# Reordered start of attention for the last image across all engines, with its first pooled-value spread moved from GpSimd to VectorE

A Trainium2 kernel in raw Bass, reviewed for correctness before it was run.

## The reference

~~~python
import numpy as np
import jax
import jax.numpy as jnp
def _softmax(x, axis=-1):
    return jax.nn.softmax(x, axis=axis)
def _gelu(x):
    return jax.nn.gelu(x, approximate=True)
def _silu(x):
    return jax.nn.silu(x)
def _sigmoid(x):
    return jax.nn.sigmoid(x)
def _layernorm(x, axis=-1, eps=1e-5):
    m = jnp.mean(x, axis=axis, keepdims=True)
    v = jnp.var(x, axis=axis, keepdims=True)
    return (x - m) / jnp.sqrt(v + eps)
def _scatter_add(tgt, idx, src, axis=0):
    return tgt.at[idx].add(src)
def _segment_sum(src, seg, n):
    return jax.ops.segment_sum(src, seg, n)
kernel_name = 'mk_conv_preact_d2_conv_nchw256_49dd4a'
def setup_inputs(seed: int = 0):
    np.random.seed(seed)
    _w = jnp.asarray
    def _rec_inputs():
        import jax
        import jax.numpy as jnp
        _gk = jax.random.key(seed)
        x = -0.0002023 + 1 * jax.random.normal(jax.random.fold_in(_gk, 1), (8, 256, 56, 56), jnp.float32)
        return x
    x = _rec_inputs()
    def _L0_conv_setup():
        import jax, jax.numpy as jnp
        import numpy as np
        KH, KW = (3, 3)
        PAD = 1
        STRIDE = 1
        IN_CH, OUT_CH = (256, 256)
        SPARSITY = 0.9
        key = jax.random.key(seed)
        kx, kw, km = jax.random.split(key, 3)
        x = jax.random.normal(kx, (8, IN_CH, 56, 56), dtype=jnp.float32)
        in_feats = IN_CH * KH * KW
        w_dense = jax.random.normal(kw, (OUT_CH, in_feats), dtype=jnp.float32) * 0.05
        mask = (jax.random.uniform(km, (OUT_CH, in_feats)) > SPARSITY).astype(jnp.float32)
        weight = w_dense * mask
        return {'x': x, 'weight': weight}
    _L0_conv_all = _L0_conv_setup()
    _L0_conv_in = {k: v for k, v in _L0_conv_all.items() if k in ('weight', )}
    del _L0_conv_all
    def _L1_conv_setup():
        import jax, jax.numpy as jnp
        from jax import lax
        import numpy as np
        WS = 4
        DIM = 8
        HEADS = 32
        TOT = 256
        CIN = 256
        COUT = 256
        NS = 1
        BN_EPS = 1e-05
        def _avg_pool5(x):
            s = lax.reduce_window(x, 0.0, lax.add, (1, 1, 5, 5), (1, 1, 1, 1), [(0, 0), (0, 0), (2, 2), (2, 2)])
            return s / 25.0
        key = jax.random.key(seed)
        k0, k1, k2 = jax.random.split(key, 3)
        B, H, W = (4, 192, 192)
        x = jax.random.normal(k0, (B, CIN, H, W), jnp.float32)
        qkv_w = jax.random.normal(k1, (3 * TOT, CIN), jnp.float32) * 0.02
        proj_w = jax.random.normal(k2, (COUT, TOT * (1 + NS)), jnp.float32) * 0.02
        bn_gamma = jnp.ones((COUT,), jnp.float32)
        bn_beta = jnp.zeros((COUT,), jnp.float32)
        bn_mean = jnp.zeros((COUT,), jnp.float32)
        bn_var = jnp.ones((COUT,), jnp.float32)
        return {'x': x, 'qkv_w': qkv_w, 'proj_w': proj_w, 'bn_gamma': bn_gamma, 'bn_beta': bn_beta, 'bn_mean': bn_mean, 'bn_var': bn_var}
    _L1_conv_all = _L1_conv_setup()
    _L1_conv_in = {k: v for k, v in _L1_conv_all.items() if k in ('qkv_w', 'proj_w', 'bn_gamma', 'bn_beta', 'bn_mean', 'bn_var', )}
    del _L1_conv_all
    return {
        "x": x,
        "L0_conv_weight": _L0_conv_in["weight"],
        "L1_conv_qkv_w": _L1_conv_in["qkv_w"],
        "L1_conv_proj_w": _L1_conv_in["proj_w"],
        "L1_conv_bn_gamma": _L1_conv_in["bn_gamma"],
        "L1_conv_bn_beta": _L1_conv_in["bn_beta"],
        "L1_conv_bn_mean": _L1_conv_in["bn_mean"],
        "L1_conv_bn_var": _L1_conv_in["bn_var"],
    }
def reference(x, L0_conv_weight, L1_conv_qkv_w, L1_conv_proj_w, L1_conv_bn_gamma, L1_conv_bn_beta, L1_conv_bn_mean, L1_conv_bn_var):
    import jax
    import jax.numpy as jnp
    def _L0_conv_ref(x, weight):
        import jax, jax.numpy as jnp
        import numpy as np
        KH, KW = (3, 3)
        PAD = 1
        STRIDE = 1
        IN_CH, OUT_CH = (256, 256)
        SPARSITY = 0.9
        patches = jax.lax.conv_general_dilated_patches(x, filter_shape=(KH, KW), window_strides=(STRIDE, STRIDE), padding=((PAD, PAD), (PAD, PAD)))
        B, F, Ho, Wo = patches.shape
        out = jnp.einsum('of,bfp->bop', weight, patches.reshape(B, F, Ho * Wo))
        return out.reshape(B, weight.shape[0], Ho, Wo)
    def _L1_conv_ref(x, qkv_w, proj_w, bn_gamma, bn_beta, bn_mean, bn_var):
        import jax, jax.numpy as jnp
        from jax import lax
        import numpy as np
        WS = 4
        DIM = 8
        HEADS = 32
        TOT = 256
        CIN = 256
        COUT = 256
        NS = 1
        BN_EPS = 1e-05
        def _avg_pool5(x):
            s = lax.reduce_window(x, 0.0, lax.add, (1, 1, 5, 5), (1, 1, 1, 1), [(0, 0), (0, 0), (2, 2), (2, 2)])
            return s / 25.0
        B, C, H, W = x.shape
        ws = WS
        Hn, Wn = (H // ws, W // ws)
        xw = x.reshape(B, C, Hn, ws, Wn, ws).transpose(0, 2, 4, 1, 3, 5)
        xw = xw.reshape(-1, C, ws, ws)
        N = xw.shape[0]
        qkv = jnp.einsum('nchw,oc->nohw', xw, qkv_w)
        pooled = _avg_pool5(qkv)
        msq = jnp.concatenate([qkv, pooled], axis=1)
        msq = msq.reshape(N, -1, 3 * DIM, ws * ws).transpose(0, 1, 3, 2)
        q = jax.nn.relu(msq[..., :DIM])
        k = jax.nn.relu(msq[..., DIM:2 * DIM])
        v = msq[..., 2 * DIM:]
        v = jnp.pad(v, ((0, 0), (0, 0), (0, 0), (0, 1)), constant_values=1.0)
        kv = jnp.einsum('ngld,nglm->ngdm', k, v)
        out = jnp.einsum('ngld,ngdm->nglm', q, kv)
        out = out[..., :-1] / (out[..., -1:] + 1e-15)
        out = out.transpose(0, 1, 3, 2).reshape(N, -1, ws, ws)
        Cw = out.shape[1]
        out = out.reshape(B, Hn, Wn, Cw, ws, ws).transpose(0, 3, 1, 4, 2, 5)
        out = out.reshape(B, Cw, H, W)
        y = jnp.einsum('nchw,oc->nohw', out, proj_w)
        inv = bn_gamma / jnp.sqrt(bn_var + BN_EPS)
        y = y * inv[None, :, None, None] + (bn_beta - bn_mean * inv)[None, :, None, None]
        return y
    def _gn(v, G=32, eps=1e-5):
        B_, C_, H_, W_ = v.shape
        g = v.reshape(B_, G, C_ // G, H_, W_)
        m = jnp.mean(g, axis=(2, 3, 4), keepdims=True)
        s = jnp.var(g, axis=(2, 3, 4), keepdims=True)
        return ((g - m) / jnp.sqrt(s + eps)).reshape(v.shape)
    def _ln_c(v, eps=1e-6):
        m = jnp.mean(v, axis=1, keepdims=True)
        s = jnp.var(v, axis=1, keepdims=True)
        return (v - m) / jnp.sqrt(s + eps)
    def _ln_t(v, eps=1e-5):
        m = jnp.mean(v, axis=-1, keepdims=True)
        s = jnp.var(v, axis=-1, keepdims=True)
        return (v - m) / jnp.sqrt(s + eps)
    def _to_tokens(v):
        B_, C_, H_, W_ = v.shape
        return v.reshape(B_, C_, H_ * W_).transpose(0, 2, 1)
    def _from_tokens(t, like):
        B_, C_, H_, W_ = like.shape
        return t.transpose(0, 2, 1).reshape(B_, C_, H_, W_)
    x = x + _L0_conv_ref(_gn(x), L0_conv_weight)
    x = x + _L1_conv_ref(_gn(x), L1_conv_qkv_w, L1_conv_proj_w, L1_conv_bn_gamma, L1_conv_bn_beta, L1_conv_bn_mean, L1_conv_bn_var)
    return x
_drawn_inputs = setup_inputs
def setup_inputs(seed=0):
    import zlib
    import numpy as np
    out = dict(_drawn_inputs(seed))
    spreads = {'L1_conv_bn_gamma': (1.0, 0.6),
     'L1_conv_bn_beta': (0.0, 0.1),
     'L1_conv_bn_mean': (0.0, 0.1),
     'L1_conv_bn_var': (1.0, 0.6)}
    factors = {}
    for name, (base, spread) in spreads.items():
        noise = np.random.default_rng([zlib.crc32(name.encode()), seed]).standard_normal(out[name].shape)
        drawn = base * np.exp(spread * noise) if base else spread * noise
        out[name] = jnp.asarray(drawn.astype(out[name].dtype))
    for name, factor in factors.items():
        out[name] = (out[name] * factor).astype(out[name].dtype)
    return out
~~~

## The kernel before

This version passed the check below.

Parts that the change does not touch are left out, as marked.

~~~python
import numpy as np
import concourse.bass as bass
from concourse import mybir
from contextlib import ExitStack
F32 = mybir.dt.float32
F32R = mybir.dt.float32r
ALU = mybir.AluOpType
ACT = mybir.ActivationFunctionType
AXIS = mybir.AxisListType
B, C, H, W = 8, 256, 56, 56
P = 128
KT = C // P
MT = C // P
HW = H * W
TAPS = 3
PADW = W + 2
PRODUCTS = (1, 2, 0, 3)
FIRST_PRODUCTS = (0, 3, 1, 2)
TAP_SCALE = (1.0, 0.5, 0.5, 1.0)
PARTS = ((0, 0), (0, 1), (1, 0))
PAIRS = W // 2
CONV_H = 14
CONV_CHUNKS = H // CONV_H
CONV_IN = CONV_H + 2
CONV_N = CONV_H * PAIRS
CONV_D = KT * CONV_IN * PAIRS
CONV_STEPS = CONV_CHUNKS * len(PRODUCTS)
ALL_STEPS = B * CONV_STEPS
XP_STEPS = 2 * CONV_CHUNKS - 1
TAPS_K = KT * TAPS * C
WS = 4
TOK = WS * WS
WIN_PER_ROW = W // WS
ROWS = H // WS
ROW_TOK = WIN_PER_ROW * TOK
NWIN = 8
TT = NWIN * TOK
WINDOWS = ROWS * WIN_PER_ROW
TILES = -(-WINDOWS // NWIN)
CHUNKS = 7
CHUNK = HW // CHUNKS
FIRST_PARTS = ((0, 4), (4, CHUNKS))
DIM = 8
G = 2 * C // P
QUADS = P // 32
HEADS_Q = 32 // DIM
PLACES = 4
QW = HEADS_Q * (DIM + 1)
HEADS_B = G * HEADS_Q
SLOTS = NWIN + 1
GN_GROUP = C // 32
GN_EPS = 1e-5
BN_EPS = 1e-5
DEN_EPS = 1e-15
POOL_SCALE = 1.0 / 25.0
HEAD_ROWS = ROWS - 2
HEAD = HEAD_ROWS * ROW_TOK
DMA = 16
SET_UP = 5
WARM_GROUP_NORM, WARM_FIRST_TILE, WARM_TILE, WARM_START = 4, 16, 12, 22
CONSTS = 10
BANK_Q = 0
BANK_KV = 1
BANK_O = 2
BANK_A = 4
BANK_G = 2
BANK_IDLE = 3
BANK_C = ((4, 5), (6, 7))
def conv_bank(v, mt):
    c, kk = v // len(PRODUCTS) % CONV_CHUNKS, v % len(PRODUCTS)
    if v < CONV_STEPS:
        return BANK_C[kk % 2][mt]
    if (c, kk) == (0, len(PRODUCTS) - 1):
        return (BANK_O, BANK_Q)[mt]
    if (c, kk) == (1, 0):
        return (BANK_KV, BANK_C[0][1])[mt]
    return BANK_C[kk % 2][mt]
def product_of(v):
    return (FIRST_PRODUCTS if v < len(PRODUCTS) else PRODUCTS)[v % len(PRODUCTS)]
def tile_units(t):
    return 2 if (t + 1) * NWIN <= WINDOWS else 1
def parts_of_tile(t):
    first, end = t * NWIN, min((t + 1) * NWIN, WINDOWS)
# ... lines 84 to 88 left out
STATS_AT = {(1 + (i + 1) // 4, (i + 1) % 4): i for i in range(CHUNKS)}
PAIRS_Q = -(-TILES // 2)
LOOPED = TILES - 5
FIRST_LOOPED = 1
SLOT_LEAD, SLOT_FIRST, SLOT_LOOP, SLOT_OUT = 160, 68, 80, (68, 44)
# ... lines 94 to 97 left out
def build(nc, x, w_conv, w_q, w_kv, w_proj, bn, gavg, pool_m, ident, hmask, vinit, out):
    ctx = ExitStack()
    with ctx:
        def sb(name, shape, dtype=F32):
            return ctx.enter_context(nc.sbuf_tensor(name, shape, dtype))
        def sem(name):
            return ctx.enter_context(nc.semaphore(name))
# ... lines 105 to 112 left out
        hm = sb("hm", [P, HEADS_Q])
        hm4 = sb("hm4", [P, PLACES * QW])
        vwin = sb("vwin", [TT, NWIN])
        vmask = sb("vmask", [TT, PLACES])
        vpraw = sb("vpraw", [TT, C])
        qmask = sb("qmask", [P, 2])
        qmaskp = sb("qmaskp", [P, 2])
# ... lines 120 to 140 left out
        kr = sb("kr", [TT, 2, 2 * C])
        ve = sb("ve", [TT, 2, PLACES, 2, C // DIM * (DIM + 1)])
        kvm = sb("kvm", [P, 2, 2, 2 * PLACES * QW])
        den = sb("den", [TT, 2, 2 * HEADS_B])
        rcp = sb("rcp", [TT, 2, 2 * HEADS_B])
# ... lines 146 to 148 left out
        ps = ctx.enter_context(nc.psum_tensor("ps", [P, 8, 512], F32))
# ... lines 150 to 177 left out
        v_ready = sem("v_ready")
        vp_raw = sem("vp_raw")
        q_ready = sem("q_ready")
        qraw_ready = sem("qraw_ready")
# ... lines 182 to 212 left out
        qsum_ready = sem("qsum_ready")
        vp_ready = sem("vp_ready")
        out_ready = sem("out_ready")
        block = ctx.enter_context(nc.Block())
# ... lines 217 to 257 left out
        def _(pe):
            def keep_warm(n, bank=BANK_IDLE):
                for _ in range(n):
                    nc.tensor.matmul(ps[:, bank, :], wkv[:, 0, 0, 0:P], wkv[:, 0, 0, :], start=True, stop=True)
# ... lines 262 to 287 left out
            def keys_values(n, e):
# ... lines 289 to 293 left out
                last.then_inc(kv_done, 1)
            def q_of_pair(tokens=2 * TT):
                for mt in range(MT):
                    for i, (part_w, part_x) in enumerate(PARTS):
# ... lines 298 to 310 left out
            def keys_times_values(h, e, units):
                for gg in range(2):
                    for r in range(units):
                        for q in range(QUADS):
                            k0 = h * C + gg * P + 32 * q
                            v0 = (gg * QUADS + q) * QW
                            last = nc.tensor.matmul(
                                ps[32 * q:32 * q + 32, BANK_A + 2 * h + r, gg * PLACES * QW:(gg + 1) * PLACES * QW],
                                kr[64 * r:64 * r + 64, e, k0:k0 + 32],
                                ve[64 * r:64 * r + 64, e, :, h, v0:v0 + QW], start=True, stop=True)
                last.then_inc(ktv_done, 1)
            def attend(e, units):
                for u in range(units):
                    for g in range(G):
                        for r in range(2):
                            for c in range(4):
                                w = 4 * u + c
                                k0 = ((g % 2) * PLACES + c) * QW
                                last = nc.tensor.matmul(
                                    ps[32 * c:32 * c + 32, BANK_O + r, (u * G + g) * QW:(u * G + g + 1) * QW],
# ... lines 331 to 349 left out
            def tile(T, pair, e, s=None, v=None):
# ... lines 351 to 358 left out
                if is_tile(2):
                    pe.wait_ge(xh_low, n3)
                    pe.wait_ge(vp_raw, n2)
                    keys_values(n3, e)
                if s == 0 and v is not None:
# ... lines 364 to 371 left out
                if is_tile(1):
# ... lines 373 to 375 left out
                    pe.wait_ge(w_loaded, DMA)
                    pe.wait_ge(vp_ready, n2)
                    keys_times_values(1, 1 - e, units(1))
                if half and s == 0:
                    pe.wait_ge(qraw_ready, pairs - 1)
                    product(*half)
                if e == 0:
                    if is_tile(2) and s != 0:
                        if is_tile(3):
                            pe.wait_ge(xh_low, n4)
                        pe.wait_ge(y_ready, n0)
                        q_of_pair(2 * TT if is_tile(3) else TT // 2)
                elif is_tile(-1):
                    pe.wait_ge(qraw_ready, pairs)
# ... lines 390 to 403 left out
                if s == 0:
# ... lines 405 to 407 left out
                    pe.wait_ge(qraw_ready, pairs - 1)
                    q_of_pair()
                if e == 0 and is_tile(-1):
                    if is_tile(2):
                        pe.wait_ge(qraw_ready, pairs)
                    else:
                        pe.wait_ge(y_ready, n0)
                    project(1 - e, 2)
                if half and s == TILES - 3:
                    pe.wait_ge(vp_raw, n3)
                    product(*half)
            def first_keys_times_values(b):
                pe.wait_ge(w_loaded, DMA)
                pe.wait_ge(v_ready, b * TILES + 1)
                keys_times_values(0, 0, 2)
                pe.wait_ge(w_loaded, DMA)
                pe.wait_ge(vp_ready, b * TILES + 1)
                keys_times_values(1, 0, 2)
            def attention(b):
                t0 = b * TILES
                v = (b + 1) * CONV_STEPS + len(PRODUCTS) if b + 1 < B else None
                p0 = b * PAIRS_Q + 1
                if b + 1 == B:
                    first_keys_times_values(b)
                if b + 1 == B:
                    at_slot(SLOT_FIRST)
                for s in range(FIRST_LOOPED):
                    tile(t0 + s, p0 + s // 2, s % 2, s, v)
                at_slot(SLOT_LOOP)
                with pe.Fori(0, LOOPED // 2) as i:
                    for e in range(2):
                        tile(t0 + i * 2 + (FIRST_LOOPED + e), p0 + i + (FIRST_LOOPED + e) // 2, (FIRST_LOOPED + e) % 2)
                for s in range(FIRST_LOOPED + LOOPED, TILES):
                    if s - FIRST_LOOPED - LOOPED < len(SLOT_OUT):
                        at_slot(SLOT_OUT[s - FIRST_LOOPED - LOOPED])
                    tile(t0 + s, p0 + s // 2, s % 2, s, v)
            def last_tile(b):
                pe.wait_ge(at_ready, (b + 1) * TILES)
                pe.wait_ge(y_ready, (b + 1) * TILES)
                project(0, 1)
            def first_tile(b):
                pe.wait_ge(xh_low, b * TILES + 1)
                keys_values(b * TILES + 1, 0)
            def second_tile(b):
                pe.wait_ge(xh_low, b * TILES + 2)
                pe.wait_ge(y_ready, b * TILES + 1)
                q_of_pair()
                pe.wait_ge(vp_raw, b * TILES + 1)
                keys_values(b * TILES + 2, 1)
            def later_chunks(b):
                for c in range(1, CONV_CHUNKS):
                    for kk in range(len(PRODUCTS)):
                        v = b * CONV_STEPS + c * len(PRODUCTS) + kk
                        if b >= 1 and (c, kk) == (1, 0):
                            continue
                        if b >= 1 and (c, kk) == (1, 1):
                            product(v, 1)
                            last_tile(b - 1)
                            continue
                        product(v, 0)
                        if b + 1 < B and (c, kk) == (CONV_CHUNKS - 1, 1):
                            group_sum(gn0_of(b + 1), 1)
                        product(v, 1)
                        if b + 1 < B and (c, kk) == (CONV_CHUNKS - 1, 0):
                            group_sum(gn0_of(b + 1), 0)
            def first_chunk(b):
                v = (b + 1) * CONV_STEPS
                product(v, 0)
                group_sum(gn1_of(b), 0)
                product(v, 1)
                group_sum(gn1_of(b), 1)
                product(v + 1, 0)
                product(v + 1, 1)
                first_tile(b)
                product(v + 2, 0)
                pooled(b * TILES + 1)
                product(v + 2, 1)
                second_tile(b)
                at_slot(SLOT_LEAD)
                product(v + 3, 0)
                pooled(b * TILES + 2)
                pe.wait_ge(conv_added, 2 * (v + 3) + 4)
                first_keys_times_values(b)
            pe.wait_ge(gav_loaded, DMA)
            for s in range(2):
                group_sum(0, s)
            for _ in range(WARM_START):
                nc.tensor.matmul(ps[:, BANK_IDLE, 0:P], gav[:], gav[:], start=True, stop=True)
            for v in range(len(PRODUCTS)):
                for mt in range(MT):
                    product(v, mt)
            for b in range(B):
                later_chunks(b)
                if b == 0:
                    pe.wait_ge(att_w_low, 1)
                    pe.wait_ge(c_loaded, CONSTS * DMA)
                if b + 1 < B:
                    first_chunk(b)
                else:
                    group_sum(gn1_of(b), 0)
                    keep_warm(WARM_GROUP_NORM)
                    group_sum(gn1_of(b), 1)
                    keep_warm(WARM_FIRST_TILE)
                    first_tile(b)
                    keep_warm(WARM_TILE)
                    pooled(b * TILES + 1)
                    second_tile(b)
                    keep_warm(WARM_TILE)
                    pooled(b * TILES + 2)
                attention(b)
            last_tile(B - 1)
        @block.scalar
        def _(act):
            def root(n):
                act.wait_ge(gn_var, n + 1)
                nc.scalar.activation(dev[:, 3, :], dev[:, 2, :], ACT.Sqrt).then_inc(root_ready, 1)
            def taps_high(k, first=0, end=KT):
                a = slice(first * TAPS, end * TAPS)
                nc.scalar.activation(wc[:, 0, k, a], wprod[k][:, a], ACT.Copy,
                                     scale=TAP_SCALE[k]).then_inc(w_high, 1)
            def split(v):
                act.wait_ge(d_ready, v + 1)
                if v >= 2:
                    act.wait_ge(conv_done, 2 * v - 2)
                nc.scalar.copy(dp[:, v % 2, 0, :], dt[:, v % 2, :]).then_inc(d_high, 1)
            def split_tile(b, t):
                act.wait_ge(xh_ready, b * TILES + t + 1)
                if t >= 2:
                    act.wait_ge(kv_done, b * TILES + t - 1)
                    act.wait_ge(q_done, b * PAIRS_Q + t // 2)
                nc.scalar.copy(xt[:, 0, :, t % 2, :], xh[:, t % 2]).then_inc(xh_high, 1)
            def keys_values(b, t):
# ... lines 540 to 545 left out
                nc.scalar.activation(kr[:, t % 2, 0:C], ps[0:TT, BANK_KV, 0:C], ACT.Relu)
                for e in range(PLACES):
                    last = nc.scalar.activation(
                        ve[:, t % 2, e, 0].rearrange("p (n m) -> p n m", m=DIM + 1)[:, :, 0:DIM],
                        ps[0:TT, BANK_KV, C:2 * C].rearrange("p (n m) -> p n m", m=DIM),
                        ACT.Copy, scale=vmask[:, e:e + 1])
                last.then_inc(v_ready, 1)
            def pooled_keys_values(b, t):
                act.wait_ge(pool_done, b * TILES + t + 1)
                nc.scalar.activation(kr[:, t % 2, C:2 * C], ps[0:TT, BANK_KV, 0:C], ACT.Relu, scale=POOL_SCALE)
                if b or t:
                    act.wait_ge(vp_ready, b * TILES + t)
                nc.scalar.activation(vpraw[:], ps[0:TT, BANK_KV, C:2 * C], ACT.Copy, scale=POOL_SCALE).then_inc(vp_raw, 1)
            def q_of_pair(b, i):
                n = 2 * TT if 2 * i + 1 < TILES else TT // 2
                act.wait_ge(q_done, b * PAIRS_Q + i + 1)
                if i >= 1:
                    act.wait_ge(qsum_ready, b * PAIRS_Q + i)
                nc.scalar.copy(qraw[:].rearrange("p (m n) -> p m n", m=MT)[:, :, 0:n],
                               ps[:, BANK_Q, :].rearrange("p (m n) -> p m n", m=MT)[:, :, 0:n]).then_inc(qraw_ready, 1)
            def q_of_tile(b, t):
                act.wait_ge(qraw_ready, b * PAIRS_Q + t // 2 + 1)
                if t >= 2:
# ... lines 569 to 606 left out
            def attention(b):
                for s in range(-1, TILES):
# ... lines 609 to 612 left out
                    if s % 2:
                        if 0 <= s and s + 2 < TILES:
                            q_of_tile(b, s + 2)
                        if s >= 0:
                            turned(b, s)
# ... lines 618 to 622 left out
                    else:
                        if 0 < s and s + 2 < TILES:
                            q_of_pair(b, s // 2 + 1)
                        if s >= 0:
                            turned(b, s)
                        if 0 <= s < TILES - 2:
                            pooled_keys_values(b, s + 2)
                        if s == 0:
                            q_of_pair(b, 1)
                        if s + 2 < TILES:
                            q_of_tile(b, s + 2)
                        if s >= 1:
                            batch_norm(b, s - 1)
# ... lines 636 to 649 left out
            def first_chunk(b):
# ... lines 651 to 658 left out
                split(v + 4)
                q_of_pair(b, 0)
                split_tile(b, 2)
                keys_values(b, 1)
                for t in range(2):
                    q_of_tile(b, t)
                pooled_keys_values(b, 1)
            act.wait_ge(bn_step, 1)
# ... lines 667 to 675 left out
            split(1)
            act.wait_ge(w_step, 2)
            taps_high(1)
            split(2)
            act.wait_ge(w_step, 3)
            taps_high(2)
            split(3)
            act.wait_ge(c_loaded, CONSTS * DMA)
            nc.scalar.copy(wkv[:, 0], wkv_raw)
            nc.scalar.copy(wq[:, 0], wq_raw).then_inc(att_w_high, 1)
            nc.scalar.copy(poolm[:], poolm_raw).then_inc(y_ready, 1)
            act.wait_ge(bn_step, 9)
            for v in range(2, len(PRODUCTS)):
                split(v + 2)
            for b in range(B):
                later_chunks(b)
                if b + 1 < B:
                    first_chunk(b)
                else:
                    root(gn1_of(b))
                    split_tile(b, 0)
                    split_tile(b, 1)
                    keys_values(b, 0)
                    pooled_keys_values(b, 0)
                    q_of_pair(b, 0)
                    split_tile(b, 2)
                    keys_values(b, 1)
                    for t in range(2):
                        q_of_tile(b, t)
                    pooled_keys_values(b, 1)
                attention(b)
            batch_norm(B - 1, TILES - 1)
        @block.vector
        def _(dve):
            def step(n, k, ins):
                ins.then_inc(gn_step, 1)
                dve.wait_ge(gn_step, 8 * n + k)
            def channel_stats(n, stats):
                for kt in range(KT):
                    last = nc.vector.bn_aggr(mv[:, kt, :], stats[:, kt, :, :].rearrange("p c s -> p (c s)"))
                last.then_inc(gn_in, 1)
            def group_means(n, dst):
                dve.wait_ge(gn_in, 2 * n + 1)
                dve.wait_ge(gsum_done, 2 * n + 1)
                step(n, 1, nc.vector.tensor_copy(dst[:, 0, :], ps[:, BANK_G, 0:KT]))
                step(n, 2, nc.vector.tensor_tensor(dev[:, 0, :], mv[:, :, 0], dst[:, 0, :], ALU.subtract))
                step(n, 3, nc.vector.tensor_tensor(dev[:, 7, :], dev[:, 0, :], dev[:, 0, :], ALU.mult))
                nc.vector.tensor_tensor(dev[:, 1, :], dev[:, 7, :], mv[:, :, 1], ALU.add).then_inc(gn_in, 1)
            def group_variances(n):
                dve.wait_ge(gsum_done, 2 * n + 2)
                nc.vector.tensor_scalar(dev[:, 2, :], ps[:, BANK_G, KT:2 * KT], GN_EPS, None,
                                        ALU.add).then_inc(gn_var, 1)
            def group_norm_end(n, dst):
                dve.wait_ge(gn_var, n + 1)
                dve.wait_ge(root_ready, n + 1)
                step(n, 4, nc.vector.reciprocal(dev[:, 4, :], dev[:, 3, :]))
                step(n, 5, nc.vector.tensor_tensor(dev[:, 5, :], dev[:, 4, :], dev[:, 2, :], ALU.mult))
                step(n, 6, nc.vector.tensor_tensor(dev[:, 6, :], dev[:, 5, :], dev[:, 3, :], ALU.add))
                step(n, 7, nc.vector.tensor_scalar(dev[:, 7, :], dev[:, 6, :], 0.5, None, ALU.mult))
                step(n, 8, nc.vector.reciprocal(dst[:, 1, :], dev[:, 7, :]))
            def stats_x(img, i):
# ... lines 737 to 739 left out
            def fill_xp(img, row, rows, to):
                for kt in range(KT):
                    last = nc.vector.tensor_scalar(
                        xp[:, kt, to:to + rows, 1:W + 1],
                        xs[:, img % 2, kt, row * W:(row + rows) * W].rearrange("p (y x) -> p y x", x=W),
                        gn0[:, 0, kt:kt + 1], gn0[:, 1, kt:kt + 1], ALU.subtract, ALU.mult)
                return last
            def xp_of_chunk(img, c):
# ... lines 748 to 827 left out
            def first_chunk(b):
# ... lines 829 to 838 left out
                group_norm_end(n, gn1)
                normalize_tile(b, 0)
                low_parts(v + 2)
                tile_low(b, 0)
                normalize_tile(b, 1)
                product_inputs(v + 3)
                tile_low(b, 1)
                add_product(v + 1, 0)
                add_product(v + 1, 1)
                low_parts(v + 3)
                kv_low_part(b, 0)
                product_inputs(v + 4)
                add_product(v + 2, 0)
                normalize_tile(b, 2)
                add_product(v + 2, 1)
                low_parts(v + 4)
                tile_low(b, 2)
                kv_low_part(b, 1)
                add_product(v + 3, 0)
                mask(b, 0, 0)
                mask(b, 0, 1)
                row_stats(v + 3, 0)
                product_inputs(v + 5)
            def normalize_tile(b, t):
                if t >= 2:
                    dve.wait_ge(xh_high, b * TILES + t - 1)
                for row, col, n, first in parts_of_tile(t):
                    for kt in range(KT):
                        last = nc.vector.tensor_scalar(
                            xh[:, t % 2, kt, first * TOK:(first + n) * TOK].rearrange("p (w r c) -> p w r c", r=WS, c=WS),
                            xs_row(b, kt, row).rearrange("p (r w c) -> p w r c", r=WS, c=WS)[:, col:col + n],
                            gn1[:, 0, kt:kt + 1], gn1[:, 1, kt:kt + 1], ALU.subtract, ALU.mult)
                last.then_inc(xh_ready, 1)
            def tile_low(b, t):
                dve.wait_ge(xh_high, b * TILES + t + 1)
                nc.vector.tensor_tensor(xt[:, 1, :, t % 2, :], xh[:, t % 2], xt[:, 0, :, t % 2, :].bitcast(F32),
                                        ALU.subtract).then_inc(xh_low, 1)
            def kv_low_part(b, t):
                dve.wait_ge(v_ready, b * TILES + t + 1)
                nc.vector.tensor_tensor(kv_part[:, 1, :], ps[0:TT, BANK_KV, :], kv_part[:, 0, :].bitcast(F32),
                                        ALU.subtract).then_inc(kv_low, 1)
            def weights(b, t):
                n = tile_units(t) * HEADS_B
                o = ps[0:TT, BANK_O:BANK_O + 2, 0:n * (DIM + 1)].rearrange("p r (h m) -> p r h m", m=DIM + 1)
                dve.wait_ge(att_done, b * TILES + t + 1)
                nc.vector.tensor_scalar(den[:, :, 0:n], o[:, :, :, DIM], DEN_EPS, None, ALU.add).then_inc(den_ready, 1)
                dve.wait_ge(den_ready, b * TILES + t + 1)
                nc.vector.reciprocal(rcp[:, :, 0:n], den[:, :, 0:n]).then_inc(rcp_ready, 1)
            def outputs(b, t):
                n = tile_units(t) * HEADS_B
                o = ps[0:TT, BANK_O:BANK_O + 2, 0:n * (DIM + 1)].rearrange("p r (h m) -> p r h m", m=DIM + 1)
                dve.wait_ge(rcp_ready, b * TILES + t + 1)
                if t >= 1:
                    dve.wait_ge(tr_done, 2 * (b * TILES + t))
                nc.vector.tensor_tensor(
                    ao[:].rearrange("p (r h m) -> p r h m", r=2, m=DIM)[:, :, 0:n, :], o[:, :, :, 0:DIM],
                    rcp[:, :, 0:n].unsqueeze(3).to_broadcast([TT, 2, n, DIM]),
                    ALU.mult).then_inc(ao_ready, 1)
            def mask(b, t, h):
                n = tile_units(t)
                dve.wait_ge(ktv_done, 2 * (b * TILES + t) + h + 1)
                nc.vector.tensor_tensor(
                    kvm[:, h, 0:n].rearrange("p r (g c) -> p r g c", g=2),
                    ps[:, BANK_A + 2 * h:BANK_A + 2 * h + n, 0:2 * PLACES * QW].rearrange("p r (g c) -> p r g c", g=2),
                    hm4[:].unsqueeze(1).unsqueeze(1).to_broadcast([P, n, 2, PLACES * QW]),
                    ALU.mult).then_inc(masked, 1)
            def attention(b):
                normalize_tile(b, 3)
                tile_low(b, 3)
                v = (b + 1) * CONV_STEPS + len(PRODUCTS)
                for s in range(TILES):
# ... lines 910 to 913 left out
                    if s + 2 < TILES:
                        kv_low_part(b, s + 2)
                    if s + 1 < TILES:
                        mask(b, s + 1, 0)
# ... lines 918 to 920 left out
                    if s + 4 < TILES:
                        normalize_tile(b, s + 4)
                        tile_low(b, s + 4)
            for q in range(QUADS):
# ... lines 925 to 934 left out
            dve.wait_ge(bn_step, 2)
            nc.vector.tensor_tensor(bnt[:, 3, :], bnt[:, 2, :], bnt[:, 0, :], ALU.mult).then_inc(bn_step, 1)
            dve.wait_ge(bn_step, 3)
            nc.vector.tensor_tensor(bnt[:, 4, :], bnt[:, 3, :], bnt[:, 1, :], ALU.add).then_inc(bn_step, 1)
            dve.wait_ge(bn_step, 4)
            nc.vector.tensor_scalar(bnt[:, 5, :], bnt[:, 4, :], 0.5, None, ALU.mult).then_inc(bn_step, 1)
            dve.wait_ge(bn_step, 5)
            nc.vector.reciprocal(bnt[:, 2, :], bnt[:, 5, :]).then_inc(bn_step, 1)
            dve.wait_ge(bn_step, 6)
            nc.vector.tensor_tensor(bni[:], bnp[:, 0, :], bnt[:, 2, :], ALU.mult).then_inc(bn_step, 1)
            dve.wait_ge(bn_step, 7)
            nc.vector.tensor_tensor(bnt[:, 3, :], bnp[:, 2, :], bni[:], ALU.mult).then_inc(bn_step, 1)
            dve.wait_ge(bn_step, 8)
            nc.vector.tensor_tensor(bns[:], bnp[:, 1, :], bnt[:, 3, :], ALU.subtract).then_inc(bn_step, 1)
# ... lines 949 to 953 left out
            def taps_low(k, first=0, end=KT):
                a = slice(first * TAPS, end * TAPS)
                dve.wait_ge(w_high, {0: 2 * end - 1, 3: 4, 1: 5, 2: 6}[k])
                last = nc.vector.scalar_tensor_tensor(wc[:, 1, k, a], wprod[k][:, a], TAP_SCALE[k],
                                                      wc[:, 0, k, a].bitcast(F32), ALU.mult, ALU.subtract)
                if end == KT:
                    last.then_inc(w_ready, 1)
# ... lines 961 to 1003 left out
            dve.wait_ge(set_up, 2)
            for n in range(PLACES):
                last = nc.vector.tensor_copy(hm4[:, n * QW:(n + 1) * QW].rearrange("p (i m) -> p i m", m=DIM + 1),
                                             hm[:].unsqueeze(2).to_broadcast([P, HEADS_Q, DIM + 1]))
            last.then_inc(set_up, 1)
            for e in range(PLACES):
                last = nc.vector.tensor_reduce(vmask[:, e:e + 1], vwin[:, e::PLACES], AXIS.X, ALU.add)
            last.then_inc(set_up, 1)
            dve.wait_ge(set_up, 4)
            for par in range(2):
                for e in range(PLACES):
                    last = nc.vector.tensor_copy(
                        ve[:, par, e].rearrange("p h (n m) -> p (h n) m", m=DIM + 1)[:, :, DIM],
                        vmask[:, e:e + 1].to_broadcast([TT, 2 * C // DIM]))
            last.then_inc(set_up, 1)
            for b in range(B):
                later_chunks(b)
                if b + 1 < B:
                    first_chunk(b)
                else:
                    dve.wait_ge(st1_done, B * (CONV_CHUNKS * MT))
                    channel_stats(gn1_of(b), st1)
                    group_means(gn1_of(b), gn1)
                    group_variances(gn1_of(b))
                    group_norm_end(gn1_of(b), gn1)
                    for t in range(2):
                        normalize_tile(b, t)
                    for t in range(2):
                        tile_low(b, t)
                    kv_low_part(b, 0)
                    normalize_tile(b, 2)
                    tile_low(b, 2)
                    kv_low_part(b, 1)
                    mask(b, 0, 0)
                    mask(b, 0, 1)
                attention(b)
        @block.gpsimd
        def _(pool):
            def pool_q(b, i):
                n = b * PAIRS_Q + i
                pool.wait_ge(qraw_ready, n + 1)
                col = qraw[:].rearrange("p (a c) -> p a c", c=WS)
                hcol = qh[:].rearrange("p (a c) -> p a c", c=WS)
                nc.gpsimd.tensor_tensor(qm[:], col[:, :, 1], col[:, :, 2], ALU.add).then_inc(q_step, 1)
                pool.wait_ge(q_step, 6 * n + 1)
                nc.gpsimd.tensor_tensor(hcol[:, :, 3], qm[:], col[:, :, 3], ALU.add)
                nc.gpsimd.tensor_tensor(hcol[:, :, 0], qm[:], col[:, :, 0], ALU.add).then_inc(q_step, 1)
                pool.wait_ge(q_step, 6 * n + 2)
                nc.gpsimd.tensor_tensor(hcol[:, :, 1:3], hcol[:, :, 0:1].to_broadcast([P, MT * 2 * TT // WS, 2]),
                                        col[:, :, 3:4].to_broadcast([P, MT * 2 * TT // WS, 2]),
                                        ALU.add).then_inc(q_step, 1)
                pool.wait_ge(q_step, 6 * n + 3)
                row_ = qh[:].rearrange("p (a r c) -> p a r c", r=WS, c=WS)
                srow = qsum[:].rearrange("p (a r c) -> p a r c", r=WS, c=WS)
                mid = qm[:].rearrange("p (a c) -> p a c", c=WS)
                nc.gpsimd.tensor_tensor(mid, row_[:, :, 1, :], row_[:, :, 2, :], ALU.add).then_inc(q_step, 1)
                pool.wait_ge(q_step, 6 * n + 4)
                if i >= 1:
                    pool.wait_ge(qp_ready, b * TILES + 2 * i)
# ... lines 1063 to 1065 left out
                nc.gpsimd.tensor_tensor(srow[:, :, 1:3, :],
                                        srow[:, :, 0:1, :].to_broadcast([P, MT * 2 * NWIN, 2, WS]),
                                        row_[:, :, 3:4, :].to_broadcast([P, MT * 2 * NWIN, 2, WS]),
                                        ALU.add).then_inc(qsum_ready, 1)
            def spread_pooled(b, t):
                pool.wait_ge(vp_raw, b * TILES + t + 1)
                if b == 0 and t == 0:
                    pool.wait_ge(set_up, SET_UP)
                nc.gpsimd.tensor_tensor(
                    ve[:, t % 2, :, 1].rearrange("p e (n m) -> p e n m", m=DIM + 1)[:, :, :, 0:DIM],
                    vpraw[:].rearrange("p (n m) -> p n m", m=DIM).unsqueeze(1).to_broadcast([TT, PLACES, C // DIM, DIM]),
                    vmask[:].unsqueeze(2).unsqueeze(3).to_broadcast([TT, PLACES, C // DIM, DIM]),
                    ALU.mult).then_inc(vp_ready, 1)
            def add_tile(b, t):
                pool.wait_ge(y_ready, b * TILES + t + 2)
                for row, col, n, first in parts_of_tile(t):
                    for mt in range(MT):
                        xrow = xs_row(b, mt, row).rearrange("p (r w c) -> p w r c", r=WS, c=WS)[:, col:col + n]
                        last = nc.gpsimd.tensor_tensor(
                            xrow, yb[:, t % 2, mt, first * TOK:(first + n) * TOK].rearrange("p (w r c) -> p w r c", r=WS, c=WS),
                            xrow, ALU.add)
                last.then_inc(out_ready, 1)
            nc.gpsimd.memset(ve[:], 0.0).then_inc(set_up, 1)
            for b in range(B):
                spread_pooled(b, 0)
                pool_q(b, 0)
                spread_pooled(b, 1)
                for s in range(TILES):
                    if s < TILES - 2:
                        spread_pooled(b, s + 2)
                    if s % 2 == 0 and s + 2 < TILES:
                        pool_q(b, s // 2 + 1)
                    if 1 <= s:
                        add_tile(b, s - 1)
                add_tile(b, TILES - 1)
def kernel(x, L0_conv_weight, L1_conv_qkv_w, L1_conv_proj_w, L1_conv_bn_gamma, L1_conv_bn_beta,
           L1_conv_bn_mean, L1_conv_bn_var):
    import concourse.bacc as bacc
    from concourse.bass_utils import run_bass_kernel_spmd
    def channels_first(w, split):
        return np.ascontiguousarray(w.reshape((split, P) + w.shape[1:]).swapaxes(0, 1))
    conv = channels_first(np.asarray(L0_conv_weight).reshape(C, C, TAPS * TAPS).transpose(1, 2, 0), KT)
    heads = np.asarray(L1_conv_qkv_w).reshape(C // DIM, 3, DIM, C).transpose(3, 1, 0, 2).reshape(C, 3 * C)
    qkv = channels_first(heads, KT)
    proj = channels_first(np.asarray(L1_conv_proj_w).T, G)
    bn = np.stack([np.asarray(v).reshape(MT, P).T for v in
                   (L1_conv_bn_gamma, L1_conv_bn_beta, L1_conv_bn_mean, L1_conv_bn_var)], axis=1)
    chan = np.arange(P)
# ... lines 1114 to 1116 left out
    pool_m = ((tok[:, None] // TOK == tok[None, :] // TOK) & (abs(y[:, None] - y[None, :]) <= 2)
              & (abs(xx[:, None] - xx[None, :]) <= 2)).astype(np.float32)
    hmask = (chan[:, None] % 32 // DIM == np.arange(HEADS_Q)[None, :]).astype(np.float32)
    vinit = np.zeros((TT, SLOTS, 2 * C // 32, 32), np.float32)
    vinit[tok, NWIN, :, tok // TOK] = 1.0
# ... lines 1122 to 1128 left out
    args = [nc.dram_tensor(n, a.shape, F32, kind="ExternalInput").ap() for n, a in arrays.items()]
    out = nc.dram_tensor("out", (B, C, H, W), F32, kind="ExternalOutput").ap()
# ... lines 1131 to 1134 left out
~~~

## The change

The last image has no following convolution to hide the latency of its first attention tiles, so its start-up chain is shortened. TensorE computes the first query pair straight after the first keys and values. It also runs the first key-value products before the second pooling, with fewer warming matmuls between steps. ScalarE and VectorE are reordered to match, and VectorE does the first pooled-value spread for this image so that GpSimd can begin pooling queries at once. Other images keep their instruction order; `second_tile` is only split into `first_pair` and `second_tile`.

~~~diff
--- before.py
+++ after.py
@@ -56,9 +56,9 @@
 HEAD_ROWS = ROWS - 2
 HEAD = HEAD_ROWS * ROW_TOK
 DMA = 16
 SET_UP = 5
-WARM_GROUP_NORM, WARM_FIRST_TILE, WARM_TILE, WARM_START = 4, 16, 12, 22
+WARM_GROUP_NORM, WARM_FIRST_TILE, WARM_TILE, WARM_POOLED, WARM_START = 4, 12, 8, 3, 22
 CONSTS = 10
 BANK_Q = 0
 BANK_KV = 1
 BANK_O = 2
@@ -427,10 +427,8 @@
                 t0 = b * TILES
                 v = (b + 1) * CONV_STEPS + len(PRODUCTS) if b + 1 < B else None
                 p0 = b * PAIRS_Q + 1
                 if b + 1 == B:
-                    first_keys_times_values(b)
-                if b + 1 == B:
                     at_slot(SLOT_FIRST)
                 for s in range(FIRST_LOOPED):
                     tile(t0 + s, p0 + s // 2, s % 2, s, v)
                 at_slot(SLOT_LOOP)
@@ -447,12 +445,13 @@
                 project(0, 1)
             def first_tile(b):
                 pe.wait_ge(xh_low, b * TILES + 1)
                 keys_values(b * TILES + 1, 0)
-            def second_tile(b):
+            def first_pair(b):
                 pe.wait_ge(xh_low, b * TILES + 2)
                 pe.wait_ge(y_ready, b * TILES + 1)
                 q_of_pair()
+            def second_tile(b):
                 pe.wait_ge(vp_raw, b * TILES + 1)
                 keys_values(b * TILES + 2, 1)
             def later_chunks(b):
                 for c in range(1, CONV_CHUNKS):
@@ -481,8 +480,9 @@
                 first_tile(b)
                 product(v + 2, 0)
                 pooled(b * TILES + 1)
                 product(v + 2, 1)
+                first_pair(b)
                 second_tile(b)
                 at_slot(SLOT_LEAD)
                 product(v + 3, 0)
                 pooled(b * TILES + 2)
@@ -508,11 +508,14 @@
                     keep_warm(WARM_GROUP_NORM)
                     group_sum(gn1_of(b), 1)
                     keep_warm(WARM_FIRST_TILE)
                     first_tile(b)
+                    first_pair(b)
                     keep_warm(WARM_TILE)
                     pooled(b * TILES + 1)
+                    keep_warm(WARM_POOLED)
                     second_tile(b)
+                    first_keys_times_values(b)
                     keep_warm(WARM_TILE)
                     pooled(b * TILES + 2)
                 attention(b)
             last_tile(B - 1)
@@ -695,14 +698,14 @@
                     root(gn1_of(b))
                     split_tile(b, 0)
                     split_tile(b, 1)
                     keys_values(b, 0)
+                    q_of_pair(b, 0)
                     pooled_keys_values(b, 0)
-                    q_of_pair(b, 0)
                     split_tile(b, 2)
+                    q_of_tile(b, 0)
                     keys_values(b, 1)
-                    for t in range(2):
-                        q_of_tile(b, t)
+                    q_of_tile(b, 1)
                     pooled_keys_values(b, 1)
                 attention(b)
             batch_norm(B - 1, TILES - 1)
         @block.vector
@@ -876,8 +879,15 @@
             def kv_low_part(b, t):
                 dve.wait_ge(v_ready, b * TILES + t + 1)
                 nc.vector.tensor_tensor(kv_part[:, 1, :], ps[0:TT, BANK_KV, :], kv_part[:, 0, :].bitcast(F32),
                                         ALU.subtract).then_inc(kv_low, 1)
+            def spread_pooled(b, t):
+                dve.wait_ge(vp_raw, b * TILES + t + 1)
+                nc.vector.tensor_tensor(
+                    ve[:, t % 2, :, 1].rearrange("p e (n m) -> p e n m", m=DIM + 1)[:, :, :, 0:DIM],
+                    vpraw[:].rearrange("p (n m) -> p n m", m=DIM).unsqueeze(1).to_broadcast([TT, PLACES, C // DIM, DIM]),
+                    vmask[:].unsqueeze(2).unsqueeze(3).to_broadcast([TT, PLACES, C // DIM, DIM]),
+                    ALU.mult).then_inc(vp_ready, 1)
             def weights(b, t):
                 n = tile_units(t) * HEADS_B
                 o = ps[0:TT, BANK_O:BANK_O + 2, 0:n * (DIM + 1)].rearrange("p r (h m) -> p r h m", m=DIM + 1)
                 dve.wait_ge(att_done, b * TILES + t + 1)
@@ -1029,14 +1039,15 @@
                     for t in range(2):
                         normalize_tile(b, t)
                     for t in range(2):
                         tile_low(b, t)
+                    normalize_tile(b, 2)
                     kv_low_part(b, 0)
-                    normalize_tile(b, 2)
+                    spread_pooled(b, 0)
                     tile_low(b, 2)
-                    kv_low_part(b, 1)
                     mask(b, 0, 0)
                     mask(b, 0, 1)
+                    kv_low_part(b, 1)
                 attention(b)
         @block.gpsimd
         def _(pool):
             def pool_q(b, i):
@@ -1086,9 +1097,10 @@
                             xrow, ALU.add)
                 last.then_inc(out_ready, 1)
             nc.gpsimd.memset(ve[:], 0.0).then_inc(set_up, 1)
             for b in range(B):
-                spread_pooled(b, 0)
+                if b + 1 < B:
+                    spread_pooled(b, 0)
                 pool_q(b, 0)
                 spread_pooled(b, 1)
                 for s in range(TILES):
                     if s < TILES - 2:
~~~

## The check

The check is the build for the chip, then a run in the instruction-level simulator with its race detector on. The run must end, and the outputs must be finite and agree with the reference within bounds. The ways it can end:

A. it passes
B. a data race: two accesses to the same memory (SBUF, PSUM or DRAM) that nothing orders, a PSUM bank conflict among them
C. a semaphore race: a wait that different increments can meet, or an increment or clear that is not ordered with a wait and can change what the wait sees
D. deadlock or hang: instructions wait on each other for ever, whether the build finds the cycle, the simulator stops, or the run times out
E. NaN or inf turns up in an output or on the way
F. wrong values: finite, but they differ from the reference by more than the check allows
G. a read of memory that was never written or still holds another tile's data, or an access out of bounds
H. the build refuses the kernel: no space, an operand or instruction that the hardware rules do not allow, or a check of the builder such as low-precision accumulation
I. the chip stops the program with an error

## The review, before the run

Below, b = 7, TILES = 25 and T0 = b*TILES. Images 0 to 6 call `first_pair(b)` then `second_tile(b)` back to back, so their order does not change.

**Deadlock: the last image traced in order.**
- PE `first_tile` needs `xh_low` T0+1. `first_pair` needs T0+2, which DVE supplies with two `tile_low` calls before anything that waits on `first_tile` or later PE work. It also needs `y_ready` T0+1, which is the previous image's last batch norm.
- ACT takes `keys_values(b,0)`, `q_of_pair(b,0)`, `pooled_keys_values(b,0)`. PE produces `kv_done`, `q_done`, `pool_done` in that same order.
- PE `pooled` needs `kv_low` T0+1. DVE reaches `kv_low_part(b,0)` after `normalize_tile(b,2)`, which waits only on `xh_high` T0+1.
- DVE `spread_pooled` needs `vp_raw` T0+1, which follows that pooling.
- PE `second_tile` needs the same `vp_raw`. `first_keys_times_values` needs `v_ready` T0+1 and `vp_ready` T0+1, the latter from DVE.
- DVE `tile_low(b,2)` needs ACT `split_tile(b,2)`, which needs `kv_done` T0+1 and the first `q_done`; both are early.
- The masks need `ktv_done` 2*T0+1 and 2*T0+2. PE issues both before it waits for `kv_low` T0+2, and DVE gives that after the masks. No cycle.

**`vp_ready`, now incremented by two engines.** Each image still gives 25 increments: for b = 7, one from DVE and 24 from GpSimd.
- The DVE increment follows `vp_raw` T0+1, and ACT raises that only after `act.wait_ge(vp_ready, b * TILES + t)` at T0. All earlier GpSimd increments have therefore landed.
- GpSimd's next one needs `vp_raw` T0+2, behind ACT's wait for `vp_ready` T0+1.
- PE's wait for T0+1 precedes the pooling that enables `vp_raw` T0+2, so only DVE can satisfy it.

**`vpraw` and `ve`.** ACT rewrites `vpraw` only after `vp_ready` T0+1, hence after DVE's read. The old contents of `ve[:,0,:,1]` were read by PE before this image's pooling, and `vp_raw` carries that order to DVE. GpSimd's earlier write is ordered by `vp_ready` T0. Initialisation is long finished, and `vmask` was completed under `set_up`.

**PSUM.** `first_keys_times_values` writes banks 4 to 7. Their convolution readers precede this image's group statistics on DVE. `mask(b,0,0)` reads banks 4 and 5 while PE may write 6 and 7. Warming writes bank 3, which is `BANK_O + 1`, but this image's first `attend` comes later in PE order and the previous image's reads are finished. `BANK_Q` is protected by `y_ready`. `BANK_KV` is protected by `kv_low`, then `vp_raw`.

**`qraw`, `qsum`.** GpSimd's `pool_q(b,0)` loses the preceding `vp_raw` wait but keeps `qraw_ready`. ACT raises that after its work for the previous image.

**`xt`.** `split_tile(b,2)` still waits for both `kv_done` and `q_done`, so the first pair has finished reading.

**Operands.** The new DVE `tensor_tensor` has three free dimensions, as `mask` and `outputs` do. Both inputs are SBUF fp32 starting at partition 0. The arithmetic is the same multiply by `vmask`.

**Least trusted: `xh[:,0]`.** `normalize_tile(b,2)` now precedes `kv_low_part(b,0)`. Formerly that call's `v_ready` wait proved `tile_low(b,0)` complete, through `xh_low`, PE and ACT. Now `tile_low(b,0)` reads `xh[:,0]`, `tile_low(b,1)` follows, and `normalize_tile(b,2)` overwrites `xh[:,0]`. The only wait is `xh_high` T0+1, which covers ACT's read but not DVE's.

What remains is DVE program order for a write after a read. The Trainium skill's PSUM page calls the VectorE queue strict FIFO. Its VectorE page reports stale same-engine results for reads after writes, which this is not. The earlier read should therefore be safe, with a whole instruction between. A detector that demanded a semaphore even here would report it. The hidden parts of `q_of_tile` and `keys_values` on ACT are a smaller uncertainty.

A 0.60, B 0.27, C 0.03, D 0.05, E 0.01, F 0.01, G 0.01, H 0.01, I 0.01

Forecast: A

## The result

The version failed with a data race.

~~~text
RaceCondition: Single-core race (core 0)
WRITE(xh) without proper synchronization with prior op READ(xh) which is DVE instruction #2969, but this WRITE is only synchronized with DVE instructions through #2968.
Prior Instruction I-26307 : DVE TensorTensor wait:S[xh_high]>=176 out=[dt.float32r@xt_set+512:[[1024, 128], [256, 2], [1, 128]]] in=[dt.float32@xh_set:[[512, 128], [1, 256]], dt.float32@xt_set:[[1024, 128], [256, 2], [1, 128]]] op=AluOpType.subtract  update:S[xh_low]++1
Current Instruction I-26311 : DVE TensorScalarPtr wait:S[xh_high]>=176 out=[dt.float32@xh_set:[[512, 128], [1, 128]]] in=[dt.float32@xs_set+6504:[[12544, 128], [4, 8], [56, 4], [1, 4]], dt.float32@gn1_set:[[4, 128], [1, 1]], dt.float32@gn1_set+2:[[4, 128], [1, 1]]] op0=AluOpType.subtract reverse0=False op1=AluOpType.mult reverse1=False apply_transpose=False is_tensor_scalar_addr=False is_scalar_tensor_tensor=False is_tensor_tensor_scan=False negate_second_output=False 
~~~

## The repair

A later version passed the same check. Against the failing version:

~~~diff
--- before.py
+++ after.py
@@ -1034,18 +1034,19 @@
                     dve.wait_ge(st1_done, B * (CONV_CHUNKS * MT))
                     channel_stats(gn1_of(b), st1)
                     group_means(gn1_of(b), gn1)
                     group_variances(gn1_of(b))
                     group_norm_end(gn1_of(b), gn1)
                     for t in range(2):
                         normalize_tile(b, t)
                     for t in range(2):
                         tile_low(b, t)
+                    dve.wait_ge(xh_low, b * TILES + 1)
                     normalize_tile(b, 2)
                     kv_low_part(b, 0)
                     spread_pooled(b, 0)
                     tile_low(b, 2)
                     mask(b, 0, 0)
                     mask(b, 0, 1)
                     kv_low_part(b, 1)
                 attention(b)
         @block.gpsimd
~~~

## Why

The race is on slot 0 of `xh`, between two VectorE instructions in the start-up of the last image.

**Placing the two instructions.** `WINDOWS` is 14 × 14 = 196, so `TILES` is 25. For b = 7, b × `TILES` is 175.
- The prior instruction is a subtract that waits for `xh_high` ≥ 176, writes `xt` and increments `xh_low`. That is `tile_low(7, 0)`, whose wait is `b * TILES + t + 1` = 176. It reads `xh[:, 0]`, which begins at offset 0 of `xh_set`.
- The current instruction is a subtract-and-multiply into `xh_set` at offset 0, also waiting for `xh_high` ≥ 176. That is the first write of `normalize_tile(7, 2)`, whose wait is `b * TILES + t - 1` = 176. Tile 2 uses slot `t % 2` = 0.

**Why nothing orders them.** `xh[:, 0]` has two readers for tile 0. ScalarE copies it in `split_tile` and raises `xh_high`. VectorE reads it again in `tile_low` and raises `xh_low`. The wait inside `normalize_tile` names only `xh_high`, so it covers the ScalarE read. It says nothing about the second reader.

Before the change, `kv_low_part(b, 0)` stood between the two and covered that reader indirectly. It waits for `v_ready` 176. ScalarE raises that after `keys_values(b, 0)`, which reads what PE's `first_tile` produced, and `first_tile` waits for `xh_low` 176. VectorE thus learnt that its own `tile_low(b, 0)` had completed.

The changed lines put `normalize_tile(b, 2)` ahead of `kv_low_part(b, 0)`, which removes that chain. Only `tile_low(b, 1)` remains in between. Its wait for `xh_high` 177 proves that `normalize_tile(b, 1)` finished, through `xh_ready`. It proves nothing about `tile_low(b, 0)`.

This fits the message: the write is synchronised through #2968, while the read is #2969. In the printed code `tile_low(b, 0)` directly follows `normalize_tile(b, 1)`, so #2968 would be the latter's last write. That last identification is inferred from code order.

**The other image path and later tiles.** In `first_chunk(b)`, `kv_low_part(b, 0)` still precedes `normalize_tile(b, 2)`. In `attention`, `kv_low_part(b, s + 2)` precedes `normalize_tile(b, s + 4)`, two tiles apart as required. `normalize_tile(b, 3)` follows `kv_low_part(b, 1)` even in the new order. Only tile 2 of the last image lost its cover.

**The repair.** It is one line, `dve.wait_ge(xh_low, b * TILES + 1)`, placed before `normalize_tile(b, 2)`. Images 0 to 6 raise `xh_low` 25 times each, giving 175. The 176th increment comes from `tile_low(7, 0)` on completion. The overwrite now waits for the end of the very read that the tool named. This is a real ordering edge and not a way round the detector.

Everything else in the change stays in the repaired version, which passed. The moved `spread_pooled`, the split into `first_pair` and `second_tile`, the early `first_keys_times_values`, the ScalarE reorder and the warming counts therefore have no part in this failure. Moving `normalize_tile(b, 2)` back behind `kv_low_part(b, 0)` should also restore the order; not run.

The evidence does not show whether any value came out wrong, because the detector reported the race first.

## On a chip

Probably no harm, but nothing shown settles it. The Trainium skill's VectorE page says a DVE operation is normally followed by a pipeline flush, and the stale same-engine results it measures are reads after writes; here a write follows a read with `tile_low(b, 1)` between them. The page does not measure that case and allows an operation that is not held to start earlier, and no chip run is shown.

## The review in hindsight

The review found the fault. Under "Least trusted: `xh[:,0]`" it named the two instructions, the lost `v_ready` chain and the one remaining wait on `xh_high` T0+1. It then chose A over B.

The step that went wrong is resting the forecast on "The earlier read should therefore be safe, with a whole instruction between." It answered whether the engine would misbehave, using strict FIFO order. The check asks whether something orders the two accesses as its race detector counts order. The review even wrote that "A detector that demanded a semaphore even here would report it", and left that open with 0.27 on B.

The code leaned the other way. Before the change every `normalize_tile(b, t)` with t ≥ 2 came after `kv_low_part(b, t - 2)` in all three places: `first_chunk`, the last-image branch and `attention`. VectorE also waits on its own semaphores elsewhere, as in `dve.wait_ge(den_ready, b * TILES + t + 1)`. The printed ones guard reads after writes, so they do not prove the rule for this case. They do show a kernel that does not treat program order on VectorE as completion. With no line to close the suspicion, B was the letter it supported.

## What to carry to other kernels

When instructions on one engine are reordered, list every reader of each reused slot, those on the writing engine included, and find the wait that covers each one. A wait in front of an unrelated step may be the only thing that proves an earlier read is finished, so moving a write ahead of it removes that order. Under this race detector, VectorE program order did not count as an order between a read and a later overwrite, even with another VectorE instruction between. A wait on the reader's own completion semaphore supplied it.
